# A change to a kernel

A Trainium2 kernel in raw Bass. Each change is traced through the code before it is run; then its result is given, and at the end why.

## The inputs

From the reference program:

~~~python
kernel_name = 'mk_xattn_seq_d1_seqx_r2_0a49e6'
~~~

The reference program's inputs, by name, type and shape:

~~~text
x: float32 [8, 1024, 512]
ctx_1024: float32 [8, 64, 512]
L0_xattn_wq: float32 [512, 512]
L0_xattn_wk: float32 [512, 512]
L0_xattn_wv: float32 [512, 512]
L0_xattn_bq: float32 [512]
L0_xattn_bk: float32 [512]
L0_xattn_bv: float32 [512]
L0_xattn_wo: float32 [512, 512]
L0_xattn_bo: float32 [512]
L0_xattn_ln1_g: float32 [512]
L0_xattn_ln1_b: float32 [512]
L0_xattn_ln2_g: float32 [512]
L0_xattn_ln2_b: float32 [512]
L0_xattn_w1: float32 [512, 2048]
L0_xattn_b1: float32 [2048]
L0_xattn_w2: float32 [2048, 512]
L0_xattn_b2: float32 [512]
~~~

## The kernel

This version passes the check below. Parts that the changes do not touch are left out, as marked.

~~~python
from contextlib import ExitStack
import numpy as np
import concourse.bass as bass
from concourse import mybir
F32 = mybir.dt.float32
F16 = mybir.dt.float16
BF16 = mybir.dt.bfloat16
I32 = mybir.dt.int32
ALU = mybir.AluOpType
ACT = mybir.ActivationFunctionType
AX_X = mybir.AxisListType.X
AX_XY = mybir.AxisListType.XY
P = 128
D = 512
KT = D // P
HEADS = 16
HD = D // HEADS
GH = P // HD
BATCH = 8
SQ = 1024
SC = 64
NCTX = BATCH * SC
FF = 2048
NJ = FF // P
CHUNK = 512
TT = CHUNK // P
HALF = CHUNK // 2
NCHUNK = BATCH * SQ // CHUNK
NPAIR = HEADS // 2
EPS = 1e-5
MASKED = -(2.0 ** 120)
LN_SCALE = 2.0 ** 10
PROB_SCALE = 2.0 ** 14
# ... lines 34 to 51 stand in the diff
    eng.wait_ge(sem, value)
def cross_attention_block(nc, x, context, wq, wk, wv, bq, bk, bv, wo, bo,
                          ln1_g, ln1_b, ln2_g, ln2_b, w1, b1, w2, b2, out):
    x_tiles = x.rearrange("b (n p) d -> (b n) p d", p=P)
    out_tiles = out.rearrange("b (n p) d -> (b n) p d", p=P)
    ctx_rows = context.rearrange("b s d -> (b s) d").rearrange("(n p) d -> p n d", p=P)
    with ExitStack() as ctx:
# ... lines 59 to 62 left out
        wq_hi, wq_lo = (sb(n, [P, KT, D], F16) for n in ("wq_hi", "wq_lo"))
        wo_hi, wo_lo = (sb(n, [P, KT, D], F16) for n in ("wo_hi", "wo_lo"))
        w1_all = sb("w1_all", [P, 2 * KT * FF], F16)
        PIECE = KT * D
        w1_pairs = w1_all[:, :].rearrange("p (n a k m) -> p n a k m", n=FF // D, a=2, k=KT)
        w2_all = sb("w2_all", [P, 2 * NJ * D], F16)
        w2_pairs = w2_all[:, :].rearrange("p (k a n) -> p k a n", k=NJ, a=2)
        w2_hi, w2_lo = w2_pairs[:, :, 0], w2_pairs[:, :, 1]
        PIECE = KT * D
# ... lines 72 to 78 left out
        early = [w1_all[:, n * PIECE:(n + 1) * PIECE].rearrange("p (k n) -> p k n", k=KT) for n in range(6)]
        wk_hi, wk_lo, wv_hi, wv_lo, ctxT_hi, ctxT_lo = early
        early_f32 = w1_all[:, 6 * PIECE:].bitcast(F32)
        bv_row = early_f32[:, 0:D]
        kv_full = [early_f32[:, (1 + n) * D:(2 + n) * D] for n in range(2)]
        bias_rows_sb = w1_all[:, 0:2 * D].bitcast(F32)
        w2_raw = [w1_all[:, 2 * n * PIECE:2 * (n + 1) * PIECE].bitcast(F32).rearrange("p (k n) -> p k n", k=KT)
                  for n in range(FF // D // 2, FF // D)]
        ARENA = 39 * D
        arena = sb("arena", [P, ARENA], F32)
        used = [0]
        def carve(words):
            used[0] += words
            assert used[0] <= ARENA
            return arena[:, used[0] - words:used[0]]
        NG = 4
        q_full = [carve(CHUNK) for _ in range(2)]
        kblk = carve(KT * GH * SC).bitcast(F16).rearrange("p (a g h k) -> p a g h k", a=2, g=KT, h=GH)
# ... lines 97 to 104 stand in the diff
        g_pair = [carve(CHUNK).bitcast(F16).rearrange("p (a n) -> p a n", a=2) for _ in range(NG)]
        raw2_at = used[0]
        x1_b = carve(TT * D)
        hT_b = carve(KT * CHUNK)
        x1 = [v.rearrange("p (t n) -> p t n", t=TT) for v in (x1_a, x1_b)]
        hT = [v.bitcast(F16).rearrange("p (a k n) -> p a k n", a=2, k=KT) for v in (hT_a, hT_b)]
        def raw(at, n):
            return arena[:, at + n * PIECE:at + (n + 1) * PIECE].rearrange("p (k n) -> p k n", k=KT)
        ctx_raw, wk_raw, wv_raw, wq_raw, wo_raw = (raw(raw_at, n) for n in range(5))
        w2_raw += [raw(raw2_at, n) for n in range(2)]
        x_sb = sb("x_sb", [P, TT, D], F32)
        xhat = sb("xhat", [P, 2, D], F32)
        act_T = sb("act_T", [P, 2, KT, CHUNK], F16)
        aT_hi, aT_lo = act_T[:, 0], act_T[:, 1]
        qT = sb("qT", [P, 2, KT, CHUNK], F16)
        qT_hi, qT_lo = qT[:, 0], qT[:, 1]
        kT_sb = sb("kT_sb", [P, 2, KT, NCTX], F16)
        v_sb = sb("v_sb", [P, 2, BATCH, D], F16)
# ... lines 123 to 129 left out
        N1, N2 = FF // D, NJ // KT
        W2_ORDER = (2, 3, 0, 1)
        NV = 6 * KT + NJ
        vec_rows = sb("vec_rows", [NV, P], F32)
        cols = sb("cols", [P, NV], F32)
        BQ, BK, G1, B1LN, G2, B2LN, B1F = (KT * n for n in range(7))
        bqp = sb("bqp", [P, KT], F32)
        bkp = sb("bkp", [P, KT], F32)
        b1p = sb("b1p", [P, NJ], F32)
        gs1 = sb("gs1", [P, KT], F32)
        gs2 = sb("gs2", [P, KT], F32)
        MC, MK, MV, MBK, MBV, MQ, MG1, MBQ, M1, M2, MG2, MB1, MO = (*range(9), 8 + N1, 8 + N1 + N2, 9 + N1 + N2,
                                                                10 + N1 + N2)
        ROUNDS = (slice(MC, MQ), slice(MQ, M1), slice(M1, MO + 1))
        maxima = sb("maxima", [P, MO + 1], F32)
        gmax = sb("gmax", [P, MO + 1], F32)
        LC, LK, LV, LBK, LBV, LQ, LBQ, L1, L2, LO, LBG = range(11)
# ... lines 147 to 150 left out
        AC, AK, AV, SK, SV, CK, CV, AQ, SQ_, CQ, CE, A1, A2, AO, SG, C1, C2, CO = range(18)
# ... lines 152 to 157 left out
        smax = sb("smax", [P, TT, HEADS], F32)
        ssum = sb("ssum", [P, TT, HEADS], F32)
        rsum = sb("rsum", [P, TT, HEADS], F32)
        def col(n):
            return scales[:, n:n + 1]
# ... lines 163 to 169 stand in the diff
        w_loaded = [sem(f"w_loaded{n}") for n in range(NW)]
        W_K, W_V, W_Q, W_O, W_1, W_2 = 0, 1, 2, 3, 4, 8
        ctx_loaded = sem("ctx_loaded")
        vecs_loaded = sem("vecs_loaded")
        bv_loaded = sem("bv_loaded")
# ... lines 175 to 180 left out
        bias_rows_ps, bias_rows_set, biases_ps = ([sem(f"{n}{i}") for i in range(2)] for n in (
            "bias_rows_ps", "bias_rows_set", "biases_ps"))
        max_ready, gmax_ready, scales_ready = ([sem(f"{n}{i}") for i in range(3)] for n in (
            "max_ready", "gmax_ready", "scales_ready"))
# ... lines 185 to 201 left out
        (t_ps, q_ps, s_ps, z_ps, v_ps, o_ps, h_ps, ff1_done, ff2_done) = (sem(n) for n in (
            "t_ps", "q_ps", "s_ps", "z_ps", "v_ps", "o_ps", "h_ps", "ff1_done", "ff2_done"))
        t_hi, t_lo, q_out, q_hi, q_lo, s_max, s_sub, e_set, s_sum, s_rec, p_norm = (sem(n) for n in (
# ... lines 205 to 213 left out
        CONV_K = convert_pieces(wk_raw, lambda k: col(AK), wk_hi, wk_lo)
        CONV_V = convert_pieces(wv_raw, lambda k: col(AV), wv_hi, wv_lo)
        CONV_Q = convert_pieces(wq_raw, lambda k: gs1[:, k:k + 1], wq_hi, wq_lo)
        CONV_O = convert_pieces(wo_raw, lambda k: col(AO), wo_hi, wo_lo)
# ... lines 218 to 220 left out
        def convert_w2(n):
            conv_w2[n] = convert_pieces(w2_raw[n], lambda k: col(A2), w2_hi[:, n * KT:(n + 1) * KT],
# ... lines 223 to 228 left out
        def conversions_at(c, position):
            if isinstance(c, int) and c == 0:
                n = position - CONV_FROM
                return [CONV_Q + n] if 0 <= n < CONV_FIRST - CONV_Q else []
            if isinstance(c, int) and c == 1:
                n = [2 * position, 2 * position + 1] if position < 2 else [position + 2]
# ... lines 235 to 242 stand in the diff
            with eng.Fori(0, BATCH - 1 - loads) as i:
                slot(2 * i + 2, 0, True, True, i + 1)
                slot(2 * i + 3, 1, True, True, None)
            if loads:
                slot(NCHUNK - 2, 0, True, True, BATCH - 1)
# ... lines 248 to 251 left out
        def _(sp):
# ... lines 253 to 258 left out
            sp.dma_start(wk_raw, wk.rearrange("(k p) n -> p k n", p=P)).then_inc(w_loaded[W_K], 16)
            sp.dma_start(wv_raw, wv.rearrange("(k p) n -> p k n", p=P)).then_inc(w_loaded[W_V], 16)
            sp.dma_start(bv_row, bv.rearrange("(a n) -> a n", a=1).to_broadcast([P, D])).then_inc(bv_loaded, 16)
            sp.dma_start(wq_raw, wq.rearrange("(k p) n -> p k n", p=P)).then_inc(w_loaded[W_Q], 16)
            for t in range(TT):
                sp.dma_start(x_sb[:, t], x_tiles[t]).then_inc(x_loaded[t], 16)
            for v, dst in ((bo, bo_row[:, :]), (b2, b2_row[:, :])):
                sp.dma_start(dst, v.rearrange("(a n) -> a n", a=1).to_broadcast([P, D])).then_inc(rows_loaded, 16)
            sp.dma_start(wo_raw, wo.rearrange("(k p) n -> p k n", p=P)).then_inc(w_loaded[W_O], 16)
            for n in range(N1):
                sp.dma_start(w1_raw[n], w1[:, n * D:(n + 1) * D].rearrange("(k p) n -> p k n", p=P)
                             ).then_inc(w_loaded[W_1 + n], 16)
            def load_w2(n):
                sp.dma_start(w2_raw[n], w2[n * D:(n + 1) * D, :].rearrange("(k p) n -> p k n", p=P)
                             ).then_inc(w_loaded[W_2 + n], 16)
# ... lines 274 to 276 left out
            for a in range(2):
                for half in (slice(0, SC), slice(SC, P)):
                    sp.dma_start(v_sb[half, a, 1::2, :], v_sb[SC:P, a, 0::2, :]).then_inc(v_moved, 16)
# ... lines 280 to 282 left out
            for a in range(2):
                sp.dma_start(v_sb[SC:P, a, 0::2, :], v_sb[0:SC, a, 0::2, :]).then_inc(v_moved, 16)
            def slot(c, par, attn, ff, batch):
                if not isinstance(c, int) or c < NCHUNK - 1:
                    for t in range(TT):
                        sp.wait_ge(x1_set, 4 * c + t + 1)
                        sp.dma_start(x_sb[:, t], x_tiles[4 * c + (TT + t)]).then_inc(x_loaded[t], 16)
# ... lines 290 to 297 left out
        def _(pool):
# ... lines 299 to 303 left out
            nc.gpsimd.affine_select(out=causal[:, :, :], in_=causal[:, :, :], compare_op=ALU.is_ge, fill=MASKED,
                                    base=0, pattern=[[0, GH], [-1, SC]], channel_multiplier=1).then_inc(const_set, 1)
            def reduce_maxima(n):
                pool.wait_ge(max_ready[n], 1)
                nc.gpsimd.partition_all_reduce(gmax[:, ROUNDS[n]], maxima[:, ROUNDS[n]], P,
                                               bass.bass_isa.ReduceOp.max).then_inc(gmax_ready[n], 1)
# ... lines 310 to 318 left out
            def slot(c, par, attn, ff, batch):
                if not attn:
                    return
                first = isinstance(c, int) and c == 0
# ... lines 323 to 325 left out
                if batch is not None:
                    wait(pool, v_ps, 4 * c)
                    if first:
                        pool.wait_ge(kv_out, KT)
                    for a in range(2):
                        keys = kT_sb[:, a, :, bass.ds(batch * SC, SC)]
                        nc.gpsimd.tensor_tensor(
                            kblk[:, a], keys.unsqueeze(2).to_broadcast([P, KT, GH, SC]),
                            mask_k[:, :].unsqueeze(1).unsqueeze(3).to_broadcast([P, KT, GH, SC]),
                            ALU.mult).then_inc(blk_set, 1)
                    if first:
                        pool.wait_ge(v_moved, 6 * 16)
                    for a in range(2):
                        vals = v_sb[:, a, bass.ds(batch, 1), :].rearrange("p b (g n) -> p (b g) n", g=NPAIR)
                        nc.gpsimd.tensor_tensor(vblk[:, a], vals,
                                                mask_v[:, :].unsqueeze(1).to_broadcast([P, NPAIR, 2 * HD]),
                                                ALU.mult).then_inc(blk_set, 1)
                if first:
                    pool.wait_ge(rows_loaded, 2 * 16)
                for t in range(TT):
                    pool.wait_ge(ln_out, 8 * c + t + 1)
                    nc.gpsimd.tensor_tensor(x_sb[:, t], x_sb[:, t], bo_row[:, :], ALU.add).then_inc(xb_set, 1)
# ... lines 348 to 350 left out
                for t in range(TT):
                    pool.wait_ge(s_rec, 4 * c + t + 1)
                    pr = probs[t].rearrange("p (h k) -> p h k", k=SC)
                    nc.gpsimd.tensor_tensor(pr, pr, rsum[:, t, :].unsqueeze(2).to_broadcast([P, HEADS, SC]),
                                            ALU.mult).then_inc(p_norm, 1)
# ... lines 356 to 366 left out
        def _(act):
            def convert(n):
                src, scale, hi, lo = conversions[n]
                for piece in range(N2):
                    if n == conv_w2[piece] - KT:
                        act.wait_ge(conv_lo, conv_w1[piece])
                    if n == conv_w1[piece] - KT and piece >= N1 // 2:
                        act.wait_ge(conv_lo, conv_w2[piece - N1 // 2])
                nc.scalar.activation(hi, src, ACT.Copy, scale=scale).then_inc(conv_hi, 1)
            def magnitudes(n):
# ... lines 377 to 385 stand in the diff
            act.wait_ge(ctxT_ps, 1)
            act.wait_ge(scales_ready[0], 1)
            for k in range(KT):
                nc.scalar.activation(ctxT_hi[:, k], ctxT_banks[k], ACT.Copy, scale=col(AC)).then_inc(ctx_hi, 1)
                convert(k)
            bias_rows(0, P, q_full[0][:, 0:P])
            for n in range(CONV_K, CONV_V):
                convert(n)
            act.wait_ge(kv_scales_ready, 1)
            for m in range(KT):
                act.wait_ge(kv_ps, m + 1)
                if m >= 2:
# ... lines 398 to 406 stand in the diff
                    if kind == "H" and t == 0 and isinstance(c, int) and c == 1:
                        act.wait_ge(conv_lo, len(conversions))
                    done, into, hi = (t_ps, t_hi, aT_hi) if kind == "T" else (h_ps, h_hi, hT[par][:, 0])
                    act.wait_ge(done, 4 * c + t + 1)
                    nc.scalar.activation(hi[:, :, t * P:(t + 1) * P], bank.rearrange("p (k n) -> p k n", k=KT),
                                         ACT.Copy).then_inc(into, 1)
                elif kind == "Q":
                    act.wait_ge(q_ps, 4 * c + t + 1)
                    wait(act, q_lo, 4 * c + (t - 1))
# ... lines 416 to 424 stand in the diff
                    for a in range(2):
# ... lines 426 to 432 stand in the diff
                    nc.scalar.activation(
                        aT_hi[:, 2 * (t % 2):2 * (t % 2) + 2, (t // 2) * HALF:(t // 2 + 1) * HALF],
                        bank.rearrange("p (m n) -> p m n", m=2), ACT.Copy, scale=1.0 / PROB_SCALE
                    ).then_inc(v_hi, 1)
            for t in range(TT):
                step(0, 0, "T", t)
# ... lines 439 to 445 stand in the diff
                        act.wait_ge(scales_ready[2], 1)
                    if ff and g < NJ:
                        act.wait_ge(ff1_done, NJ * c + (g + 1 - NJ))
                        if g >= 2:
                            act.wait_ge(g_lo, NJ * c + (g - 1 - NJ))
                        else:
                            wait(act, g_lo, NJ * c + (-NJ))
                        nc.scalar.activation(gelu_full[g % 2], ff1_ps[:, g % 2, :], ACT.Gelu,
                                             bias=b1p[:, g:g + 1], scale=col(C1)).then_inc(g_full, 1)
                    for position in (2 * g, 2 * g + 1):
                        if attn:
                            for kind, t in plan(c, position):
                                step(c, par, kind, t)
                        for n in conversions_at(c, position):
                            convert(n)
                        if first and position in SUMS:
                            magnitudes(SUMS[position])
            slots(act, slot)
        @block.vector
        def _(dve):
            links = [0]
            def link(ins):
                links[0] += 1
                ins.then_inc(chain, 1)
                dve.wait_ge(chain, links[0])
# ... lines 471 to 475 left out
            for h in range(GH):
                last = nc.vector.memset(mask_k[HD * h:HD * (h + 1), h:h + 1], 1.0)
            last.then_inc(const_dve, 1)
            for r in range(2):
                last = nc.vector.memset(mask_v[SC * r:SC * (r + 1), HD * r:HD * (r + 1)], 1.0)
            last.then_inc(const_dve, 1)
# ... lines 482 to 490 left out
            def norm_apply(c, n, src):
                dve.wait_ge(ln_rstd, 8 * c + n + 1)
                k = n % TT
                if n < 2:
                    wait(dve, h_ps, 4 * c + (n - 1))
                elif n < TT:
                    dve.wait_ge(t_ps, 4 * c + (n - 1))
                elif k < 2:
                    dve.wait_ge(t_ps, 4 * c + (k + 3))
                else:
                    dve.wait_ge(h_ps, 4 * c + (k - 1))
                nc.vector.tensor_scalar(xhat[:, k % 2, :], src, mv[:, n, 0:1], rstd[:, n:n + 1],
                                        ALU.subtract, ALU.mult).then_inc(ln_out, 1)
            def low(lo, src, factor, hi, done):
                nc.vector.scalar_tensor_tensor(lo, src, factor, hi, ALU.mult, ALU.subtract).then_inc(done, 1)
            def convert(n):
                src, scale, hi, lo = conversions[n]
                dve.wait_ge(conv_hi, n + 1)
                low(lo, src, scale, hi, conv_lo)
            dve.wait_ge(cols_ps, 1)
            nc.vector.tensor_copy(cols[:, :], at_ps[:, 0, 0:NV]).then_inc(cols_set, 1)
            dve.wait_ge(cols_set, 1)
            def absmax(n, src, axis=AX_X, done=None):
                nc.vector.tensor_reduce(maxima[:, n:n + 1], src, axis, ALU.max, apply_absolute_value=True
                                        ).then_inc(done or chain, 1)
                links[0] += done is None
# ... lines 517 to 521 left out
            dve.wait_ge(w_loaded[W_K], 16)
            absmax(MK, wk_raw, AX_XY)
            dve.wait_ge(w_loaded[W_V], 16)
# ... lines 525 to 527 left out
            def bounds(first, last=None):
                return bound[:, first:(first if last is None else last) + 1]
            def a(first, last=None):
                return power[:, first:(first if last is None else last) + 1]
            def r(first, last=None):
                return inverse[:, first:(first if last is None else last) + 1]
            def gm(first, last=None):
                return gmax[:, first:(first if last is None else last) + 1]
            def sc(first, last=None):
                return scales[:, first:(first if last is None else last) + 1]
            def times(out, *terms):
                src, *rest = terms
                if len(rest) == 1:
                    link(nc.vector.tensor_scalar(out, src, rest[0], None, ALU.mult))
                else:
                    link(nc.vector.tensor_scalar(out, src, rest[0], rest[1], ALU.mult, ALU.mult))
            def powers(first, last):
                link(nc.vector.tensor_scalar(a(first, last).bitcast(I32), bounds(first, last).bitcast(I32),
                                             0x7F800000, None, ALU.bitwise_and))
                link(nc.vector.reciprocal(r(first, last), a(first, last)))
            dve.wait_ge(gmax_ready[0], 1)
            link(nc.vector.tensor_scalar(bounds(LC, LV), gm(MC, MV), TINY, None, ALU.max))
            times(tmp[:, :], bounds(LK, LV), bounds(LC), float(D))
            link(nc.vector.tensor_tensor(bounds(LBK, LBV), tmp[:, :], gm(MBK, MBV), ALU.add))
            powers(LC, LBV)
            nc.vector.tensor_scalar(sc(AC, AV), r(LC, LV), 2.0 ** 13, None, ALU.mult).then_inc(scales_ready[0], 1)
            dve.wait_ge(scales_ready[0], 1)
            times(sc(SK, SV), r(LBK, LBV), 2.0 ** 14)
            times(tmp[:, :], r(LBK, LBV), a(LC), 2.0 ** -12)
            link(nc.vector.tensor_tensor(sc(CK, CV), tmp[:, :], a(LK, LV), ALU.mult))
            times(bv_row, bv_row, col(SV))
            nc.vector.tensor_scalar(bkp[:, :], cols[:, BK:BK + KT], col(SK), None, ALU.mult
                                    ).then_inc(kv_scales_ready, 1)
            for k in range(KT):
# ... lines 562 to 590 stand in the diff
            def feed_forward_bias():
                dve.wait_ge(biases_ps[1], 1)
                link(nc.vector.tensor_tensor(
                    b1p[:, :].rearrange("p (n b) -> p b n", b=KT),
                    bias_cols[1].rearrange("p (b n r) -> p b n r", b=KT, n=N1)[:, :, :, 0],
                    cols[:, B1F:B1F + NJ].rearrange("p (n b) -> p b n", b=KT), ALU.add))
                absmax(MB1, b1p[:, :], done=max_ready[2])
            def feed_forward_scales():
                dve.wait_ge(gmax_ready[2], 1)
                link(nc.vector.reduce_max(tmp[:, 0:1], gm(M1, M2 - 1), AX_X))
                link(nc.vector.reduce_max(bounds(L2), gm(M2, MG2 - 1), AX_X))
                link(nc.vector.tensor_copy(bounds(LO), gm(MO)))
                link(nc.vector.tensor_scalar(bounds(L2, LO), bounds(L2, LO), TINY, None, ALU.max))
                link(nc.vector.tensor_scalar(tmp[:, 0:1], tmp[:, 0:1], TINY, None, ALU.max))
                link(nc.vector.tensor_scalar(tmp[:, 1:2], gm(MG2), TINY, None, ALU.max))
                times(bounds(L1), tmp[:, 0:1], tmp[:, 1:2])
                link(nc.vector.scalar_tensor_tensor(bounds(LBG), bounds(L1), LN_BOUND, gm(MB1), ALU.mult, ALU.add))
                powers(L1, LBG)
                times(sc(A1, AO), r(L1, LO), 2.0 ** 13)
                times(gs2[:, :], cols[:, G2:G2 + KT], col(A1))
                times(sc(SG), r(LBG), 2.0 ** 14)
                times(sc(C1), a(L1), 2.0 ** -23)
                times(sc(C2), a(LBG), a(L2), 2.0 ** -27)
                nc.vector.tensor_scalar(sc(CO), a(LBV), a(LO), 2.0 ** -27, ALU.mult, ALU.mult
                                        ).then_inc(scales_ready[2], 1)
                dve.wait_ge(scales_ready[2], 1)
            def T_step(c, t):
                dve.wait_ge(t_hi, 4 * c + t + 1)
                rows = slice(t * P, (t + 1) * P)
                low(aT_lo[:, :, rows], at_ps[:, t % 2, :].rearrange("p (k n) -> p k n", k=KT), 1.0,
                    aT_hi[:, :, rows], t_lo)
                if t < 2:
                    norm_apply(c, t + 2, x_sb[:, t + 2])
            def pair_from(full, hi, lo):
                link(nc.vector.tensor_copy(hi, full))
                nc.vector.tensor_tensor(lo, full, hi, ALU.subtract).then_inc(kv_out, 1)
# ... lines 627 to 633 stand in the diff
                link(nc.vector.scalar_tensor_tensor(kv_full[0], ff1_ps[:, n % 2, :], col(CV), bv_row,
# ... lines 635 to 643 stand in the diff
                        work()
                for n in conversions_at(c, position):
                    convert(n)
            def slot(c, par, attn, ff, batch):
                if attn and not (isinstance(c, int) and c == 0):
                    for t in range(TT):
                        dve.wait_ge(x_loaded[t], 16 * (c + 1))
                        norm_stats(c, t, x_sb[:, t])
                    for t in range(2):
                        norm_apply(c, t, x_sb[:, t])
                def step(kind, t):
                    bank = at_ps[:, t % 2, :]
                    tiles = bank.rearrange("p (k n) -> p k n", k=KT)
                    if kind == "T":
                        T_step(c, t)
                    elif kind == "H":
                        dve.wait_ge(h_hi, 4 * c + t + 1)
                        rows = slice(t * P, (t + 1) * P)
                        low(hT[par][:, 1, :, rows], tiles, 1.0, hT[par][:, 0, :, rows], h_lo)
                        if t < 2:
                            norm_apply(c, TT + t + 2, x1[par][:, t + 2])
                    elif kind == "Q":
                        dve.wait_ge(q_out, 4 * c + t + 1)
                        nc.vector.tensor_copy(qT_hi[:, t], q_full[t % 2]).then_inc(q_hi, 1)
                        dve.wait_ge(q_hi, 4 * c + t + 1)
# ... lines 669 to 691 stand in the diff
                        cut = (slice(None), slice(2 * (t % 2), 2 * (t % 2) + 2),
                               slice((t // 2) * HALF, (t // 2 + 1) * HALF))
                        low(aT_lo[cut], bank.rearrange("p (m n) -> p m n", m=2), 1.0 / PROB_SCALE, aT_hi[cut], v_lo)
                    elif kind == "O":
                        dve.wait_ge(o_ps, 4 * c + t + 1)
                        dve.wait_ge(xb_set, 4 * c + t + 1)
                        wait(dve, out_stored[t], 16 * c + (-16))
                        nc.vector.scalar_tensor_tensor(x1[par][:, t], bank, col(CO), x_sb[:, t],
                                                       ALU.mult, ALU.add).then_inc(x1_set, 1)
                        dve.wait_ge(x1_set, 4 * c + t + 1)
                        norm_stats(c, TT + t, x1[par][:, t])
                        if t in (1, 2):
                            norm_apply(c, TT + t - 1, x1[par][:, t - 1])
                for g in range(GROUPS):
                    if attn:
                        for kind, t in plan(c, 2 * g):
                            step(kind, t)
# ... lines 709 to 730 left out
        def _(pe):
            def triple(out_ap, pairs):
                last, n = None, 3 * len(pairs)
                i = 0
                for (s_hi, s_lo), (m_hi, m_lo) in pairs:
                    for s, m in ((s_hi, m_hi), (s_hi, m_lo), (s_lo, m_hi)):
                        last = nc.tensor.matmul(out_ap, s, m, start=(i == 0), stop=(i == n - 1))
# ... lines 738 to 741 left out
            nc.tensor.transpose(at_ps[:, 0, 0:NV], vec_rows[:, :], ident[0:NV, 0:NV]).then_inc(cols_ps, 1)
            pe.wait_ge(ctx_loaded, 16)
            for k in range(KT):
                for n in range(KT):
                    last = nc.tensor.transpose(ff2_ps[:, k, n * P:(n + 1) * P], ctx_raw[:, n, k * P:(k + 1) * P],
                                               ident[:, :])
            last.then_inc(ctxT_ps, 1)
            def bias_rows(n, ln_b, weight):
                quarter = P // KT
                for k in range(KT):
                    for m in range(KT):
                        w = weight(k, m)
                        last = nc.tensor.matmul(bias_bank[n][m * quarter:(m + 1) * quarter, 0:w.shape[-1]],
                                                cols[:, ln_b + k:ln_b + k + 1].to_broadcast([P, quarter]), w,
                                                start=(k == 0), stop=(k == KT - 1))
                last.then_inc(bias_rows_ps[n], 1)
            def bias_columns(n, width, rows):
                pe.wait_ge(bias_rows_set[n], 1)
                for b in range(width // P):
                    last = nc.tensor.transpose(bias_cols[n][:, b * P:(b + 1) * P], rows[:, b * P:(b + 1) * P], ident[:, :])
                last.then_inc(biases_ps[n], 1)
            pe.wait_ge(cols_set, 1)
            pe.wait_ge(w_loaded[W_Q], 16)
            bias_rows(0, B1LN, lambda k, m: wq_raw[:, k, m * P:(m + 1) * P])
# ... lines 766 to 772 stand in the diff
                pe.wait_ge(ln_out, 8 * c + t + 1)
                if t < 2:
# ... lines 775 to 781 stand in the diff
                if m >= 2:
                    pe.wait_ge(k_full_set, m - 1)
                cut = slice(m * P, (m + 1) * P)
                triple(ff1_ps[:, m % 2, :], [((wk_hi[:, k, cut], wk_lo[:, k, cut]), (ctxT_hi[:, k], ctxT_lo[:, k]))
                                             for k in range(KT)]).then_inc(kv_ps, 1)
            pe.wait_ge(conv_lo, CONV_V)
            for n in range(KT):
# ... lines 789 to 792 left out
                cut = slice(n * P, (n + 1) * P)
                triple(ff1_ps[:, n % 2, :], [((ctxT_hi[:, k, cut], ctxT_lo[:, k, cut]), (wv_hi[:, k], wv_lo[:, k]))
                                             for k in range(KT)]).then_inc(kv_ps, 1)
                T_step(0, n)
            pe.wait_ge(conv_lo, CONV_Q)
            pe.wait_ge(const_set, 2)
            pe.wait_ge(const_dve, 3)
            def slot(c, par, attn, ff, batch):
                def step(kind, t):
                    bank = at_ps[:, t % 2, :]
                    rows = slice(t * P, (t + 1) * P)
                    if kind == "T":
                        T_step(c, t)
                    elif kind == "Q":
                        if t == 0:
                            pe.wait_ge(t_lo, 4 * c + 4)
                        elif t >= 2:
                            pe.wait_ge(q_out, 4 * c + (t - 1))
                        triple(bank, [((wq_hi[:, k, rows], wq_lo[:, k, rows]), (aT_hi[:, k], aT_lo[:, k]))
                                      for k in range(KT)]).then_inc(q_ps, 1)
                    elif kind == "S":
                        if t == 0:
# ... lines 815 to 824 stand in the diff
                                nc.tensor.matmul(into, ident_bf[:, :], causal[:, :, :].rearrange("p h k -> p (h k)"),
                                                 start=True, stop=False)
                            for i, (s, m) in enumerate(((qT_hi, kh), (qT_hi, kl), (qT_lo, kh))):
                                last = nc.tensor.matmul(into, s[:, g, rows], m, start=(i == 0 and not masked),
                                                        stop=(i == 2))
# ... lines 830 to 841 stand in the diff
                            pe.wait_ge(blk_set, 4 * batch + 4)
                        for i in range(2):
                            m = 2 * (t % 2) + i
                            for n, (s, mv_) in enumerate(((0, pT_hi), (0, pT_lo), (1, pT_hi))):
                                for e in range(2):
                                    last = nc.tensor.matmul(
                                        at_ps[SC * e:SC * (e + 1), t % 2, i * HALF:(i + 1) * HALF],
                                        vblk[:, s, 2 * m + e], mv_[:, 2 * m + e], start=(n == 0), stop=(n == 2))
                        last.then_inc(v_ps, 1)
                    elif kind == "O":
                        if t == 0:
                            if isinstance(c, int) and c == 0:
                                pe.wait_ge(conv_lo, CONV_O)
                            pe.wait_ge(v_lo, 4 * c + 4)
                        elif t >= 2:
                            pe.wait_ge(x1_set, 4 * c + (t - 1))
                        triple(bank, [((aT_hi[:, k, rows], aT_lo[:, k, rows]), (wo_hi[:, k], wo_lo[:, k]))
                                      for k in range(KT)]).then_inc(o_ps, 1)
                    elif kind == "H":
                        pe.wait_ge(ln_out, 8 * c + (TT + t + 1))
                        if t < 2:
# ... lines 863 to 877 stand in the diff
                            pe.wait_ge(conv_lo, conv_w1[g // KT])
                        if g == 0:
                            pe.wait_ge(h_lo, 4 * c)
                        if g >= 2:
                            pe.wait_ge(g_full, NJ * c + (g - 1 - NJ))
                        else:
                            wait(pe, g_full, NJ * c + (-NJ))
                        cut = slice(g % KT * P, (g % KT + 1) * P)
                        triple(ff1_ps[:, g % 2, :], [((w1_pairs[:, g // KT, 0, k, cut], w1_pairs[:, g // KT, 1, k, cut]), (old[:, 0, k], old[:, 1, k]))
                                                     for k in range(KT)]).then_inc(ff1_done, 1)
                    if attn:
                        for kind, t in plan(c, 2 * g):
                            step(kind, t)
                    if ff and g >= LAG:
                        j = g - LAG
                        pe.wait_ge(g_lo, NJ * c + (j + 1 - NJ))
                        if j == 0:
                            wait(pe, out_set, 4 * c + (-TT))
# ... lines 896 to 898 left out
                        for t in range(TT):
                            rows = slice(t * P, (t + 1) * P)
                            for i, (s, m) in enumerate(((0, w2_hi), (0, w2_lo), (1, w2_hi))):
                                last = nc.tensor.matmul(ff2_ps[:, t, :], pair[:, s, rows], m[:, j],
                                                        start=(j == 0 and i == 0), stop=(j == NJ - 1 and i == 2))
                            if j == NJ - 1:
                                last.then_inc(ff2_done, 1)
# ... lines 906 to 924 left out
~~~

## The check

Each version is built for the chip and then run in the instruction-level simulator with its race detector on. The run must end, and the outputs must be finite and agree with the reference within bounds. A version can fail by a data race, a semaphore race, a deadlock, NaN or inf, wrong values, a read of memory that it has not written, or a refusal by the build. The simulator fills memory that was never written with NaN and refuses most reads of bytes that still belong to an earlier tile. The race detector takes semaphore waits and drains, with what follows from them, as order. Queue order serves between TensorE's matmuls and transposes, except in the row-tile case below; on another engine it does not order a compute instruction's write after an earlier compute instruction's read, whatever the distance. It also counts as data races, when nothing orders them, two engines on one PSUM bank and 32-partition quadrant, reads included; two matmuls from different row tiles of one tiling mode into one bank and quadrant; and two Pool instructions in which different Q7 cores both read or both write the same 16 partitions, the cores being counted from each operand's start partition. A wait on an engine's compute instruction covers its earlier compute instructions. Most reads of SBUF or PSUM bytes last written under another tensor's name are refused, padding included.

## Change 1, to the kernel above

~~~diff
--- before.py
+++ after.py
@@ -34,18 +34,29 @@
 LN_BOUND = D
 LAG = 2
 TINY = 1e-18
-CONV_FROM = 20
 GROUPS = NJ + LAG
 PLAN = {
     2: [("T", 0)], 3: [("T", 1)], 4: [("T", 2)], 5: [("T", 3)],
     6: [("Q", 0)], 7: [("Q", 1)], 8: [("Q", 2)], 9: [("Q", 3)],
     10: [("S", 0)], 12: [("S", 1)], 13: [("S", 2)], 15: [("S", 3)],
-    16: [("E", 0)],
+    16: [("E", 0), ("E", 1), ("E", 2), ("E", 3)],
     19: [("Z", 0)], 20: [("Z", 1)], 21: [("V", 0), ("V", 1)],
     22: [("Z", 2)], 23: [("Z", 3)], 24: [("V", 2), ("V", 3)],
     25: [("O", 0)], 26: [("O", 1)], 27: [("O", 2)], 28: [("O", 3)],
     30: [("H", 0)], 31: [("H", 1)], 32: [("H", 2)], 33: [("H", 3)],
 }
+PLAN_FIRST = {
+    0: [("Q", 0)], 1: [("Q", 1)], 2: [("Q", 2)], 3: [("Q", 3)],
+    4: [("S", 0)], 5: [("S", 1)], 6: [("E", 0)], 7: [("S", 2)], 8: [("E", 1)], 9: [("S", 3)],
+    10: [("E", 2)], 11: [("E", 3)],
+    12: [("Z", 0)], 13: [("Z", 1)], 14: [("V", 0), ("V", 1)],
+    15: [("Z", 2)], 16: [("Z", 3)], 17: [("V", 2), ("V", 3)],
+    18: [("O", 0)], 19: [("O", 1)], 20: [("O", 2)], 21: [("O", 3)],
+    22: [("H", 0)], 23: [("H", 1)], 24: [("H", 2)], 25: [("H", 3)],
+}
+BIAS_ROWS_AT, BIAS_COLUMNS_AT = 4, 6
+SCALES_AT = 11
+CONV_FROM = 12
 def wait(eng, sem, value):
     if isinstance(value, int) and value <= 0:
         return
@@ -97,8 +108,10 @@
         vblk = carve(D).bitcast(F16).rearrange("p (a g n) -> p a g n", a=2, g=NPAIR)
         raw_at = used[0]
         probs = [carve(HEADS * SC) for _ in range(TT)]
-        pT = carve(NPAIR * HALF).bitcast(F16).rearrange("p (a g n) -> p a g n", a=2, g=NPAIR)
+        pT_words = carve(NPAIR * HALF)
+        pT = pT_words.bitcast(F16).rearrange("p (a g n) -> p a g n", a=2, g=NPAIR)
         pT_hi, pT_lo = pT[:, 0], pT[:, 1]
+        unused = pT_words[:, 0:PIECE // 2].bitcast(BF16)
         x1_a = carve(TT * D)
         hT_a = carve(KT * CHUNK)
         gelu_full = [carve(CHUNK) for _ in range(2)]
@@ -163,7 +176,6 @@
         ff2_ps = ctx.enter_context(nc.psum_tensor("ff2_ps", [P, TT, D], F32))
         ff1_ps = ctx.enter_context(nc.psum_tensor("ff1_ps", [P, 2, CHUNK], F32))
         at_ps = ctx.enter_context(nc.psum_tensor("at_ps", [P, 2, CHUNK], F32))
-        scores = at_ps[:, :, :].rearrange("p a (h k) -> p (a h) k", k=SC)
         bias_bank = (at_ps[:, 1, :], ff1_ps[:, 0, :])
         bias_cols = (at_ps[:, 0, :], ff1_ps[:, 1, :])
         NW = 12
@@ -235,8 +247,9 @@
                 return [CONV_FIRST + k for k in n if CONV_FIRST + k < len(conversions)]
             return []
         def plan(c, position):
-            return [(kind, t) for kind, t in PLAN.get(position, []) if not (isinstance(c, int) and c == 0 and kind == "T")]
-        BIAS_GROUP = 5
+            return (PLAN_FIRST if isinstance(c, int) and c == 0 else PLAN).get(position, [])
+        def halves(c, t):
+            return ff2_ps[:, 0:2, :] if isinstance(c, int) and c == 0 and t % 2 else at_ps[:, :, :]
         def slots(eng, slot, loads=False):
             slot(0, 0, True, False, 0)
             slot(1, 1, True, True, None)
@@ -377,9 +390,9 @@
                 act.wait_ge(w_loaded[n], 16)
                 wait(act, sums_ready, list(SUMS.values()).index(n))
                 src, column = (wo_raw, MO) if n == W_O else (w2_raw[n - W_2], M2 + n - W_2)
-                nc.scalar.activation(ff2_ps[:, :, :], src, ACT.Abs, accum_out=maxima[:, column:column + 1]
+                nc.scalar.activation(unused, src.rearrange("p k n -> p (k n)"), ACT.Abs, accum_out=maxima[:, column:column + 1]
                                      ).then_inc(sums_ready, 1)
-            SUMS = {5: W_O, 6: W_2 + W2_ORDER[0], 7: W_2 + W2_ORDER[1], 9: W_2 + W2_ORDER[2], 10: W_2 + W2_ORDER[3]}
+            SUMS = {0: W_O, 1: W_2 + W2_ORDER[0], 2: W_2 + W2_ORDER[1], 3: W_2 + W2_ORDER[2], 4: W_2 + W2_ORDER[3]}
             def bias_rows(n, width, into):
                 act.wait_ge(bias_rows_ps[n], 1)
                 nc.scalar.activation(into, bias_bank[n][:, 0:width], ACT.Copy).then_inc(bias_rows_set[n], 1)
@@ -398,9 +411,6 @@
                     act.wait_ge(kv_out, m - 1)
                 nc.scalar.activation(kv_full[m % 2], ff1_ps[:, m % 2, :], ACT.Identity,
                                      bias=bkp[:, m:m + 1], scale=col(CK)).then_inc(k_full_set, 1)
-                if m == 0:
-                    act.wait_ge(scales_ready[1], 1)
-                convert(CONV_V + m)
             def step(c, par, kind, t):
                 bank = at_ps[:, t % 2, :]
                 if kind in "TH":
@@ -416,9 +426,8 @@
                     nc.scalar.activation(q_full[t % 2], bank, ACT.Identity, bias=bqp[:, t:t + 1],
                                          scale=col(CQ)).then_inc(q_out, 1)
                 elif kind == "E":
-                    for u in range(TT):
-                        act.wait_ge(s_sub, 4 * c + u + 1)
-                        nc.scalar.activation(probs[u], probs[u], ACT.Exp, scale=col(CE)).then_inc(e_set, 1)
+                    act.wait_ge(s_sub, 4 * c + t + 1)
+                    nc.scalar.activation(probs[t], probs[t], ACT.Exp, scale=col(CE)).then_inc(e_set, 1)
                 elif kind == "Z":
                     if t % 2 == 0:
                         wait(act, v_ps, 4 * c + t)
@@ -426,7 +435,7 @@
                         act.wait_ge(z_ps, 8 * c + 2 * t + a + 1)
                         nc.scalar.activation(
                             pT_hi[:, a * KT:(a + 1) * KT, (t % 2) * P:(t % 2 + 1) * P],
-                            at_ps[:, a, :].rearrange("p (k n) -> p k n", k=KT),
+                            halves(c, t)[:, a].rearrange("p (k n) -> p k n", k=KT),
                             ACT.Copy, scale=PROB_SCALE).then_inc(z_hi, 1)
                 elif kind == "V":
                     act.wait_ge(v_ps, 4 * c + t + 1)
@@ -439,7 +448,7 @@
             def slot(c, par, attn, ff, batch):
                 first = isinstance(c, int) and c == 0
                 for g in range(GROUPS):
-                    if first and g == BIAS_GROUP:
+                    if first and 2 * g == BIAS_ROWS_AT:
                         act.wait_ge(kv_out, 2 * KT)
                         bias_rows(1, D, bias_rows_sb)
                     if first and 2 * g == CONV_FROM:
@@ -562,29 +571,31 @@
                 dve.wait_ge(ctx_hi, k + 1)
                 low(ctxT_lo[:, k], ctxT_banks[k], col(AC), ctxT_hi[:, k], ctx_lo)
                 convert(k)
-            dve.wait_ge(w_loaded[W_Q], 16)
-            absmax(MQ, wq_raw, AX_XY)
-            dve.wait_ge(biases_ps[0], 1)
-            link(nc.vector.tensor_tensor(bqp[:, :], bias_cols[0][:, 0:P:P // KT], cols[:, BQ:BQ + KT], ALU.add))
-            absmax(MBQ, bqp[:, :], done=max_ready[1])
-            for t in range(TT):
+            for n in range(CONV_K, CONV_V):
+                convert(n)
+            def query_bias():
+                dve.wait_ge(w_loaded[W_Q], 16)
+                absmax(MQ, wq_raw, AX_XY)
+                dve.wait_ge(biases_ps[0], 1)
+                link(nc.vector.tensor_tensor(bqp[:, :], bias_cols[0][:, 0:P:P // KT], cols[:, BQ:BQ + KT], ALU.add))
+                absmax(MBQ, bqp[:, :], done=max_ready[1])
+            def first_stats(t):
                 dve.wait_ge(x_loaded[t], 16)
                 norm_stats(0, t, x_sb[:, t])
-            for n in range(CONV_K, CONV_V):
-                convert(n)
-            dve.wait_ge(gmax_ready[1], 1)
-            link(nc.vector.tensor_scalar(gm(MQ, MG1), gm(MQ, MG1), TINY, None, ALU.max))
-            times(bounds(LQ), gm(MQ), gm(MG1))
-            link(nc.vector.scalar_tensor_tensor(bounds(LBQ), bounds(LQ), LN_BOUND, gm(MBQ), ALU.mult, ALU.add))
-            powers(LQ, LBQ)
-            times(sc(AQ), r(LQ), 2.0 ** 13)
-            times(gs1[:, :], cols[:, G1:G1 + KT], col(AQ))
-            times(sc(SQ_), r(LBQ), 2.0 ** 14)
-            times(sc(CQ), r(LBQ), a(LQ), 2.0 ** -9)
-            times(sc(CE), a(LBQ), a(LBK), 2.0 ** -28 * float(HD) ** -0.5)
-            nc.vector.tensor_scalar(bqp[:, :], bqp[:, :], col(SQ_), None, ALU.mult).then_inc(scales_ready[1], 1)
-            for t in range(2):
-                norm_apply(0, t, x_sb[:, t])
+            def query_scales():
+                dve.wait_ge(gmax_ready[1], 1)
+                link(nc.vector.tensor_scalar(gm(MQ, MG1), gm(MQ, MG1), TINY, None, ALU.max))
+                times(bounds(LQ), gm(MQ), gm(MG1))
+                link(nc.vector.scalar_tensor_tensor(bounds(LBQ), bounds(LQ), LN_BOUND, gm(MBQ), ALU.mult, ALU.add))
+                powers(LQ, LBQ)
+                times(sc(AQ), r(LQ), 2.0 ** 13)
+                times(gs1[:, :], cols[:, G1:G1 + KT], col(AQ))
+                times(sc(SQ_), r(LBQ), 2.0 ** 14)
+                times(sc(CQ), r(LBQ), a(LQ), 2.0 ** -9)
+                times(sc(CE), a(LBQ), a(LBK), 2.0 ** -28 * float(HD) ** -0.5)
+                nc.vector.tensor_scalar(bqp[:, :], bqp[:, :], col(SQ_), None, ALU.mult).then_inc(scales_ready[1], 1)
+            beside_keys = [query_bias, lambda: (first_stats(0), first_stats(1)), query_scales,
+                           lambda: (first_stats(2), first_stats(3))]
             def feed_forward_maximum(n):
                 dve.wait_ge(w_loaded[W_1 + n], 16)
                 absmax(M1 + n, w1_raw[n], AX_XY)
@@ -627,7 +638,9 @@
             for m in range(KT):
                 dve.wait_ge(k_full_set, m + 1)
                 pair_from(kv_full[m % 2], kT_sb[:, 0, m], kT_sb[:, 1, m])
-                convert(CONV_V + m)
+                beside_keys[m]()
+            for t in range(2):
+                norm_apply(0, t, x_sb[:, t])
             for n in range(KT):
                 dve.wait_ge(kv_ps, KT + n + 1)
                 dve.wait_ge(kv_out, KT + n)
@@ -635,9 +648,10 @@
                                                     ALU.mult, ALU.add))
                 pair_from(kv_full[0], v_sb[:, 0, 2 * n], v_sb[:, 1, 2 * n])
                 T_step(0, n)
-            first_slot = {6 + n: [lambda n=n: feed_forward_maximum(n)] for n in range(N1)}
-            first_slot[2 * BIAS_GROUP + 2] = [feed_forward_bias]
-            first_slot[15] = [feed_forward_scales]
+                convert(CONV_V + n)
+            first_slot = {n: [lambda n=n: feed_forward_maximum(n)] for n in range(N1)}
+            first_slot[BIAS_COLUMNS_AT] = [feed_forward_bias]
+            first_slot[SCALES_AT] = [feed_forward_scales]
             def aside(c, position):
                 if isinstance(c, int) and c == 0:
                     for work in first_slot.get(position, []):
@@ -669,23 +683,23 @@
                         nc.vector.tensor_tensor(qT_lo[:, t], q_full[t % 2], qT_hi[:, t], ALU.subtract).then_inc(q_lo, 1)
                     elif kind == "S":
                         dve.wait_ge(s_ps, 4 * c + t + 1)
+                        scores = halves(c, t).rearrange("p a (h k) -> p (a h) k", k=SC)
                         nc.vector.tensor_reduce(smax[:, t, :], scores, AX_X, ALU.max).then_inc(s_max, 1)
                         dve.wait_ge(s_max, 4 * c + t + 1)
                         nc.vector.tensor_tensor(probs[t].rearrange("p (h k) -> p h k", k=SC), scores,
                                                 smax[:, t, :].unsqueeze(2).to_broadcast([P, HEADS, SC]),
                                                 ALU.subtract).then_inc(s_sub, 1)
                     elif kind == "E":
-                        for u in range(TT):
-                            dve.wait_ge(e_set, 4 * c + u + 1)
-                            nc.vector.reduce_sum(ssum[:, u, :], probs[u].rearrange("p (h k) -> p h k", k=SC), AX_X
-                                                 ).then_inc(s_sum, 1)
-                            dve.wait_ge(s_sum, 4 * c + u + 1)
-                            nc.vector.reciprocal(rsum[:, u, :], ssum[:, u, :]).then_inc(s_rec, 1)
+                        dve.wait_ge(e_set, 4 * c + t + 1)
+                        nc.vector.reduce_sum(ssum[:, t, :], probs[t].rearrange("p (h k) -> p h k", k=SC), AX_X
+                                             ).then_inc(s_sum, 1)
+                        dve.wait_ge(s_sum, 4 * c + t + 1)
+                        nc.vector.reciprocal(rsum[:, t, :], ssum[:, t, :]).then_inc(s_rec, 1)
                     elif kind == "Z":
                         for a in range(2):
                             dve.wait_ge(z_hi, 8 * c + 2 * t + a + 1)
                             cut = (slice(None), slice(a * KT, (a + 1) * KT), slice((t % 2) * P, (t % 2 + 1) * P))
-                            low(pT_lo[cut], at_ps[:, a, :].rearrange("p (k n) -> p k n", k=KT), PROB_SCALE,
+                            low(pT_lo[cut], halves(c, t)[:, a].rearrange("p (k n) -> p k n", k=KT), PROB_SCALE,
                                 pT_hi[cut], z_lo)
                     elif kind == "V":
                         dve.wait_ge(v_hi, 4 * c + t + 1)
@@ -766,7 +780,7 @@
             bias_columns(0, P, q_full[0])
             def transposes(source, bank, done):
                 for k in range(KT):
-                    last = nc.tensor.transpose(at_ps[:, bank, k * P:(k + 1) * P], source[:, k * P:(k + 1) * P],
+                    last = nc.tensor.transpose(bank[:, k * P:(k + 1) * P], source[:, k * P:(k + 1) * P],
                                                ident[:, :])
                 last.then_inc(done, 1)
             def T_step(c, t):
@@ -775,7 +789,7 @@
                     wait(pe, h_lo, 4 * c + (t - 1))
                 else:
                     pe.wait_ge(t_lo, 4 * c + (t - 1))
-                transposes(xhat[:, t % 2, :], t % 2, t_ps)
+                transposes(xhat[:, t % 2, :], at_ps[:, t % 2, :], t_ps)
             pe.wait_ge(ctx_lo, KT)
             pe.wait_ge(conv_lo, CONV_K)
             for m in range(KT):
@@ -815,10 +829,12 @@
                             pe.wait_ge(q_lo, 4 * c + 4)
                             if batch is not None:
                                 pe.wait_ge(blk_set, 4 * batch + 2)
+                        elif isinstance(c, int) and c == 0:
+                            wait(pe, s_sub, t - 1)
                         else:
                             pe.wait_ge(s_sub, 4 * c + t)
                         for g in range(KT):
-                            into = at_ps[:, g // 2, (g % 2) * GH * SC:(g % 2 + 1) * GH * SC]
+                            into = halves(c, t)[:, g // 2, (g % 2) * GH * SC:(g % 2 + 1) * GH * SC]
                             kh, kl = (kblk[:, a, g].rearrange("p h k -> p (h k)") for a in range(2))
                             masked = batch is not None and t == 0
                             if masked:
@@ -830,12 +846,15 @@
                         last.then_inc(s_ps, 1)
                     elif kind == "Z":
                         pe.wait_ge(p_norm, 4 * c + t + 1)
+                        first = isinstance(c, int) and c == 0
+                        if first and t == 0:
+                            pe.wait_ge(s_sub, TT)
                         for a in range(2):
                             if t == 2:
                                 pe.wait_ge(v_lo, 4 * c + a + 1)
-                            elif t % 2:
+                            elif t % 2 and not first:
                                 pe.wait_ge(z_lo, 8 * c + 2 * t + a - 1)
-                            transposes(probs[t][:, a * D:(a + 1) * D], a, z_ps)
+                            transposes(probs[t][:, a * D:(a + 1) * D], halves(c, t)[:, a], z_ps)
                     elif kind == "V":
                         pe.wait_ge(z_lo, 8 * c + 4 * (t // 2 + 1))
                         if batch is not None:
@@ -863,15 +882,15 @@
                             pe.wait_ge(x1_set, 4 * c + (t + 3))
                         else:
                             pe.wait_ge(h_lo, 4 * c + (t - 1))
-                        transposes(xhat[:, t % 2, :], t % 2, h_ps)
+                        transposes(xhat[:, t % 2, :], bank, h_ps)
                 old = hT[1 - par]
                 for g in range(GROUPS):
-                    if isinstance(c, int) and c == 0 and g == BIAS_GROUP:
+                    if isinstance(c, int) and c == 0 and 2 * g == BIAS_ROWS_AT:
                         for n in range(N1):
                             pe.wait_ge(w_loaded[W_1 + n], 16)
                         pe.wait_ge(kv_out, 2 * KT)
                         bias_rows(1, B2LN, lambda k, m: w1_raw[m][:, k])
-                    if isinstance(c, int) and c == 0 and g == BIAS_GROUP + 1:
+                    if isinstance(c, int) and c == 0 and 2 * g == BIAS_COLUMNS_AT:
                         bias_columns(1, D, bias_rows_sb)
                     if ff and g < NJ:
                         if g % KT == 0 and isinstance(c, int) and c == 1:
~~~

### Trace

1. The hunks in order.
- `PLAN` splits "E" out per tile at position 16. `PLAN_FIRST` gives chunk 0 its own plan without "T". `CONV_FROM` goes 20 to 12, and the bias and scale positions get names.
- `pT_words` is named, and `unused` is a BF16 view of its first `PIECE // 2` words.
- `scores` goes. `plan` picks a table, and `halves(c, t)` gives `ff2_ps[:, 0:2]` for odd t in chunk 0 and `at_ps` otherwise.
- ScalarE: `magnitudes` writes `unused` instead of `ff2_ps`, and `SUMS` moves to positions 0 to 4. Three lines leave the key loop, among them `convert(CONV_V + m)`. "E" and "Z" are rewritten, and the bias rows sit at position 4.
- VectorE: the V conversions move up. Query bias, statistics and scales run beside the keys. `convert(CONV_V + m)` leaves the key loop and `convert(CONV_V + n)` enters the value loop. "S", "E" and "Z" are rewritten.
- TensorE: `transposes` takes a bank AP. "S", "Z" and "H" follow, with changed waits on `s_sub` and `z_lo`.

2. `unused`: is the size right, and is the memory dead? PIECE = 4 * 512 = 2048. `PIECE // 2` = 1024 words, or 2048 BF16 elements, which matches a `[P, KT, D]` source flattened to 2048. `pT_words` is 8 * 256 = 2048 words, so the slice fits. From `raw_at`, `probs` takes 4096 words (raw 0 and 1) and pT takes raw 2, which is `wv_raw`. The four V conversions read `wv_raw` on both engines. `magnitudes` first runs at position 0 of slot 0, after "Q" 0 there. That step needs `q_ps`, which follows TensorE's `pe.wait_ge(conv_lo, CONV_Q)`, so all V conversions would be over. The first "Z" write of `pT_hi` on ScalarE comes at position 12, after `magnitudes` at 4, and "Z" waits on `z_ps`, many steps later. ScalarE may write BF16 into SBUF, so the operand is legal.

3. The meaning of the conversion constants. ScalarE runs `convert(k)` for k = 0..3, then `range(CONV_K, CONV_V)`. TensorE waits `conv_lo >= CONV_K` before keys, `CONV_V` before values and `CONV_Q` before queries. So each constant is the count after its own weight: CONV_K = 4, CONV_V = 8, CONV_Q = 12, CONV_O = 16. Pieces 8..11 are the four wq pieces, and 12..15 are wo.

4. Who now converts wq? VectorE's `convert(n)` waits `dve.wait_ge(conv_hi, n + 1)` and then writes lo. ScalarE's `convert(n)` writes hi and increments `conv_hi` by 1. On VectorE the call is moved: `convert(CONV_V + n)` after `T_step(0, n)`, for n = 0..3, waiting for `conv_hi` 9, 10, 11, 12. On ScalarE the removed lines are:
`if m == 0: act.wait_ge(scales_ready[1], 1)` and `convert(CONV_V + m)`.
Does another ScalarE line issue pieces 8..11?

5. Walk ScalarE from its first conversion. `convert(k)` for 0..3 gives `conv_hi` = 4. `bias_rows(0, ...)` follows. `for n in range(CONV_K, CONV_V)` gives `conv_hi` = 8. The key loop does four `kv_full` activations and no conversion. Then come `for t in range(TT): step(0, 0, "T", t)` and the slots. "T" has no conversion. The slot converts through `conversions_at(c, position)`. For c = 0 it returns `[CONV_Q + n]` with n = position - 12, so nothing before position 12, and at position 12 it returns piece 12, not 8. For c = 1 it begins at `CONV_FIRST`, no lower than CONV_Q. So no printed ScalarE line issues 8..11.

6. Could a hidden line hold them? The hunk at old 398 has 9 lines, becoming 6. The hunks at 416, 426 and 439 start at offsets +10, +9 and +9, which agree with the visible edits. Old lines 433 to 438 are the printed "V" activation and the "T" loop, so nothing is hidden between the key loop and `def slot`. The gap at 356 to 366 precedes `def _(act)`.

7. Could later ScalarE increments release VectorE anyway? `conv_hi` counts blindly, so piece 12 at position 12 would supply the ninth count. Before that, at position 0, ScalarE runs "Q" 0 and waits `q_ps >= 1`. TensorE's first "Q" triple is after `pe.wait_ge(conv_lo, CONV_Q)`, that is 12. `conv_lo` is incremented only by VectorE's `convert`: 4 for K and 4 for V give 8, and the ninth needs `conv_hi >= 9`. The cycle is ScalarE on `q_ps`, TensorE on `conv_lo`, VectorE on `conv_hi`.

8. In fact the stop comes sooner. VectorE at n = 0 runs the pair, `T_step(0, 0)`, then `convert(8)`, and waits for `conv_hi` 9 with 8 present. `T_step(0, 1)` on VectorE never runs, so `t_lo` stays at 1. TensorE's `T_step(0, 3)` needs `t_lo >= 2`, so `t_ps` stops at 3 at most and ScalarE's "T" 3, which needs 4, waits too. Every one of these engines is blocked for good.

9. Is anything reached earlier that fails another way? In the key loop `beside_keys[0]` waits `biases_ps[0]`. TensorE issues that before the keys, after ScalarE's `bias_rows_set`, which comes after ScalarE's conversions 0..3 and needs `bias_rows_ps[0]`, which TensorE signals before it, and VectorE has run its own part of those conversions. `query_scales` at m = 2 waits `gmax_ready[1]` after `query_bias` has signalled `max_ready[1]`, so no cycle arises there. `at_ps` bank 0 is read as `bias_cols[0]` before `norm_apply(0, 0)`, whose `ln_out` gates the first transpose into it. `scales` columns AQ to CE are written beside ScalarE's read of `col(CK)`, a different column. `kv_full` reuse keeps `act.wait_ge(kv_out, m - 1)`. No race appears before the stop.

10. The slot changes, briefly. Chunk 0's odd scores in `ff2_ps` banks 0 and 1, with `wait(pe, s_sub, t - 1)`, give each pair of banks its previous reader. "Z" 0 waits for `s_sub` 4, and "Z" 2 and 3 are covered by `v_lo` or by the "V" step's `z_lo` wait. All of this lies after the stop and does not decide.

11. Weighing. The lost ScalarE conversion of wq is certain on every schedule: its only replacement call is on VectorE, which waits for an increment nobody sends. The forecast is a deadlock while chunk 0's value loop is running, before any output is written.

Verdict before the run: it deadlocks (chance of passing: 3 in 100).

### Result

The version deadlocked.

~~~text
DeadlockException: Deadlock detected!
simulate(): machine quiescent with 37 timeline(s) still parked — deadlock:
  core 0 I-1415: parked on SemWait { wait: SyncWait { sync_type: semaphore, id: 142, ant_name: Some("conv_hi"), wait_mode: sem_ge_imm, wait_value: Some(9), wait_reg: None }, receive_overhead_ns: 7 }
  core 0 I-2817: parked on SemWait { wait: SyncWait { sync_type: semaphore, id: 146, ant_name: Some("kv_out"), wait_mode: sem_ge_imm, wait_value: Some(6), wait_reg: None }, receive_overhead_ns: 29 }
  core 0 I-332: parked on SemWait { wait: SyncWait { sync_type: semaphore, id: 147, ant_name: Some("v_moved"), wait_mode: sem_ge_imm, wait_value: Some(96), wait_reg: None }, receive_overhead_ns: 35 }
~~~

## Trying a fix

Steps 4 to 8 found it: I-1415 is VectorE's `convert(8)`, wanting `conv_hi` 9 with 8 sent. ScalarE needs `scales_ready[1]` and pieces 8 to 11 restored; its "T" loop matches VectorE's new order. The `kv_out` 6 and `v_moved` 96 waits likely follow.

~~~diff
--- before.py
+++ after.py
@@ -446,4 +446,7 @@
             for t in range(TT):
                 step(0, 0, "T", t)
+                if t == 0:
+                    act.wait_ge(scales_ready[1], 1)
+                convert(CONV_V + t)
             def slot(c, par, attn, ff, batch):
                 first = isinstance(c, int) and c == 0
~~~

ScalarE sends `conv_hi` 9 to 12, each after the "T" step that VectorE takes first, so `conv_lo` reaches 12. `query_scales` signals from the key loop and needs nothing of this loop, so the restored wait closes no cycle; it also orders `gs1`, `bqp` and `CE`. Slot 0 then runs for the first time: a second fault could hide there, most likely in the left-out Pool waits or `CONV_FIRST`, but the printed counts fit. Chance of passing: 88 in 100.

The patched version passed the check.

The run confirms that the restored ScalarE conversions end the deadlock; the patched version was not run on a chip. The patch cures the fault and keeps the change's plan. It gives up some freedom: ScalarE's "T" 1 to 3 now stand behind conversions. The code shows another place, between the key loop and the "T" loop. That `kv_out` and `v_moved` "likely follow" rested partly on left-out lines, and the run bears it out.

## Why change 1 failed

The rule comes from the code: a wait needs an increment that some engine can still issue, and only ScalarE's `convert` increments `conv_hi`. Before the change, the deleted lines of ScalarE's key loop supplied it for the four wq pieces, after `scales_ready[1]`.

A chip would hang too: the Trainium skill's page on debugging hangs names unsatisfiable semaphore waits as a cause.

The trace in hindsight. The forecast was right. Steps 4, 5 and 8 decided it.

Step 7 is false in "The cycle is ScalarE on `q_ps`": ScalarE never reaches "Q" 0, since its "T" 3 needs `t_ps` 4 and only 3 arrive; step 8 has this. Step 7's "TensorE on `conv_lo`" is also false: TensorE never gets to `pe.wait_ge(conv_lo, CONV_Q)`, since `T_step(0, 3)`, which comes before it, needs `t_lo` 2 and only 1 arrives.

Step 5's `CONV_FIRST` bound rested on a left-out value, but chunk 1 lies after the stop. The patched version's pass supports steps 2 and 10 on `unused` and the `ff2_ps` banks, in the simulator only.

To carry over. When work that one engine signals and another waits for is moved in a schedule, count the increments and the waits on every engine: each count still waited for needs its increments issued at points that do not themselves depend on that wait.
